# A change to a kernel

A Trainium2 kernel in raw Bass. Each change is traced through the code before it is run; then its result is given, and at the end why.

## The inputs

From the reference program:

~~~python
kernel_name = 'mk_gnn_ffn_d1_gnn_r8_f9ee32'
~~~

The reference program's inputs, by name, type and shape:

~~~text
x: float32 [6250, 256]
src: int32 [200000]
dst: int32 [200000]
edge_type_16: int32 [200000]
L0_gnn_relvectors: float32 [16, 256]
L0_gnn_w_ih: float32 [768, 256]
L0_gnn_w_hh: float32 [768, 256]
L0_gnn_b_ih: float32 [768]
L0_gnn_b_hh: float32 [768]
L0_ffn_Wg: float32 [256, 8]
L0_ffn_bg: float32 [8]
L0_ffn_W1: float32 [8, 256, 512]
L0_ffn_b1: float32 [8, 512]
L0_ffn_W2: float32 [8, 512, 256]
L0_ffn_b2: float32 [8, 256]
~~~

## The kernel

This version passes the check below. Parts that the changes do not touch are left out, as marked.

~~~python
from contextlib import ExitStack
from math import ceil, floor, sqrt
import numpy as np
import concourse.bass as bass
from concourse import mybir
F32 = mybir.dt.float32
BF16 = mybir.dt.bfloat16
F16 = mybir.dt.float16
F32R = mybir.dt.float32r
I32 = mybir.dt.int32
I16 = mybir.dt.int16
U8 = mybir.dt.uint8
U32 = mybir.dt.uint32
ALU = mybir.AluOpType
ACT = mybir.ActivationFunctionType
AX = mybir.AxisListType.X
ds = bass.ds
N, D, E, R = 6250, 256, 200000, 16
NE, H = 8, 512
KT = D // 128
HS = H // 128
EPS = 1e-5
UP = 2048.0
DOWN = 1.0 / UP
BIG = 1.0e6
CH = 128
GC = 4
GE = GC * CH
GROUPS = 392
RT = -(-GROUPS // 128)
WIN = 48
STEP_G = 2
# ... lines 33 to 39 stand in the diff
IDXR = 8
LEAD = 4
STEPS = GROUPS // STEP_G
# ... lines 43 to 49 stand in the diff
GMAX = max(z[4] for z in ZONES)
IOTA = HI * AWX
MERGE = 256
ROWS_IN = 3
SUB = 125
T = 2 * SUB
TILES = N // T
LN_ROWS = 48
LN_J = 8
LN_CH = LN_ROWS // LN_J
# ... lines 60 to 67 stand in the diff
LIVE = 3 * T
LAPS = (N - 1) // LIVE
BANDS = 5
BT = TILES // BANDS
TB = 256
RS = 6528
BLOCKS = (2 * N + NE * (TB - 1)) // TB
XR = 6
PADS = TB
WCH = 1024
WJOBS = 16
def edge_groups():
    out = []
    for first, end, k, aw, _ in reversed(ZONES):
        out += [(row, c, k, aw) for row in range(end - 1, first - 1, -1) for c in range(GC - k, -1, -k)]
    return out
def edge_batches():
    out, at = [], 0
    for first, end, k, aw, size in reversed(ZONES):
        n = (end - first) * GC // k
        assert n % size == 0 and size * aw <= 128 and first % 2 == 0
        out += [(at + m * size, size, aw) for m in range(n // size)]
        at += n
    return out
GROUPED = edge_groups()
BATCHED = edge_batches()
BATCHES = len(BATCHED)
BATCH_OF = [b for b, (_, size, _) in enumerate(BATCHED) for _ in range(size)]
LAST_OF = [first + size - 1 for first, size, _ in BATCHED]
def node_at(edge):
    return N * (min(max(edge, 0), E) / E) ** 2
def merge_start(b):
    return int(node_at(GE * GROUPED[LAST_OF[b]][0] - SLACK))
HEADC = max(T * (BOUNDARY + 1), max(merge_start(b) for b in range(BATCHES)) + MERGE)
RING0 = HEADC
ACOLS = HEADC + LIVE + WIN
assert HEAD % 2 == 0
def edges_to(t):
    p = sqrt(T * t / N)
    return E * p, 6 * sqrt(E * p * (1 - p)) + 100
def plan():
    cost = np.cumsum([k * 0.5 + 0.09 * aw for _, _, k, aw in GROUPED])
    half = [int((c - 1e-9) / cost[-1] * FREE_FROM) for c in cost]
    piece_at, added_at = {}, []
    for b in range(BATCHES):
        first = half[LAST_OF[b]] + 1
        end = half[BATCHED[b + 2][0]] if b + 2 < BATCHES else first + 4
        assert end > first
        for n in range(end - first):
            piece_at[first + n] = (b, n, end - first)
        added_at.append(end + 4)
    ready = []
    for t in range(TILES):
        at = 0
        if t >= BOUNDARY:
            row = GROUPS if t == TILES - 1 else min(GROUPS, ceil(sum(edges_to(t + 1)) / GE))
            at = max(at, row - HEAD + 1)
# ... lines 125 to 129 left out
    order, begin, h, left = [], [], WJOBS, list(range(TILES))
    while left:
        can = [t for t in left if ready[t] <= h + 2]
        if can and (not begin or h >= begin[-1] + SPACE):
# ... lines 134 to 142 left out
ENDS = max(BEGIN[-1] + 14, HALVES + 4)
# ... lines 144 to 178 left out
def limits():
    lo, hi = np.zeros(RT * 128), np.full(RT * 128, 4.0 * N)
    for row in range(HEAD, GROUPS):
        read = [t for t, h in zip(ORDER, READ) if h < row - HEAD + 2 and t >= BOUNDARY]
# ... lines 183 to 193 left out
def shape_constants():
    ident = np.eye(128, dtype=np.float32)
    ramp = np.tile(np.concatenate([np.arange(WIN), np.arange(R), np.zeros(128 * len(WIDTHS))]).astype(np.float32), (128, 1))
    for n, aw in enumerate(WIDTHS):
        ramp[:, WIN + R + 128 * n:WIN + R + 128 * (n + 1)] = np.arange(128)[None, :] // aw == np.arange(128)[:, None]
# ... lines 199 to 201 left out
    tail = row >= HEAD
# ... lines 203 to 220 left out
def gnn_ffn_kernel(nc, x, src, dst, etype, rel, w_ih, w_hh, b_ih, b_hh, Wg, bg, W1, b1, W2, b2,
                   c_ident, c_ramp, c_cols, c_half, out):
    h_dram = nc.dram_tensor("h_table", [N, PD], F16).ap()
    w_dram = nc.dram_tensor("w_parts", [NE, 128, 4 * WCH], F16).ap()
# ... lines 225 to 227 left out
    with ExitStack() as ctx:
        def sb(name, shape, dt=F32):
            return ctx.enter_context(nc.sbuf_tensor(name, shape, dt))
        def sem(name):
            return ctx.enter_context(nc.semaphore(name))
        ident = sb("ident", [128, 128])
        ident16 = sb("ident16", [128, 128], F16)
        ramp = sb("ramp", [128, WIN + R])
        twice = sb("twice", [128, 2 * IOTA], F16)
# ... lines 237 to 241 left out
        tri = sb("tri", [128, 256], F16)
        rowc = sb("rowc", [128, NROWC])
        rels = sb("rels", [128, PARTS, D], BF16)
        wg = sb("wg", [128, KT, NE])
        wg3 = sb("wg3", [128, KT, PARTS, NE], BF16)
# ... lines 247 to 263 left out
        src_t = sb("src_t", [128, GROUPS * GC], I16)
        dst_t = sb("dst_t", [128, GROUPS * GC], I16)
        typ_t = sb("typ_t", [128, GROUPS * GC], U8)
        base_i = sb("base_i", [1, GROUPS - HEAD], I32)
# ... lines 268 to 279 left out
        rstd = sb("rstd", [128, 2, LN_J])
        nmr = sb("nmr", [128, 2, LN_J])
        idx = sb("idx", [128, IDXR, SC], I32)
        onehot = sb("onehot", [128, 2, SC, WIN], F16)
        onetype = sb("onetype", [128, 2, FULL], F16)
        cts = sb("cts", [128, STEP_G * WIN], F16)
        ramp_w = sb("ramp_w", [128, WIN])
        with ExitStack() as third:
            def late(name, shape, dt=F32):
                return third.enter_context(nc.sbuf_tensor(name, shape, dt))
            w_all = late("w_all", [128, NE, 4 * WCH], F16)
            late("w_gap", [128, (HI * PD + 2 * HIS * 128 - NE * 4 * WCH) // 2])
            late("w_gap2", [128, 4 * WCH])
            xrows = late("xrows", [128, XR, 2, D + 1])
            gT = late("gT", [128, 2, HS, TB])
            gh = late("gh", [128, 2, HS, TB], F16)
            gl = late("gl", [128, 2, HS, TB], F16)
            xh = late("xh", [128, 2, KT, TB], F16)
            xl = late("xl", [128, 2, KT, TB], F16)
            yo = late("yo", [128, 2, 2, D])
            b2bc = late("b2bc", [128, NE, D])
            b1cur = late("b1cur", [128, 2, HS])
            le = late("le", [1, BLOCKS, NE])
            len_ = late("len", [1, BLOCKS, NE])
            brow = late("brow", [1, 8, BLOCKS])
            firsts = late("firsts", [1, 2 * BLOCKS], I32)
            brow_i = late("brow_i", [1, 2 * BLOCKS], I32)
            tab = late("tab", [1, 2 * BLOCKS], I32)
            nb = late("nb", [1, 8 * NE])
            nb_i = late("nb_i", [1, 2 * NE], I32)
        with ExitStack() as first:
            def early(name, shape, dt=F32):
                return first.enter_context(nc.sbuf_tensor(name, shape, dt))
            early("h_place", [128, HI * PD], F16)
            nat = early("nat", [128, 3, RT, GE])
            tmin = early("tmin", [128, GE])
            wnat = early("wnat", [128, 2, 6, D])
            ones = early("ones", [128, 128])
            bias_rows = early("bias_rows", [44, 128])
            early("xc_gap", [128, (HI * PD + 2 * HIS * 128 + RING_G * GC * PD) // 2 - HI * PD // 2 - 3 * RT * GE - GE - 12 * D - 256])
            xc = early("xc", [128, XB, LN_J, D])
            lap_is = early("lap_is", [128, RT * GC, LAPS])
            lap = early("lap", [128, RT, GC])
            viol = early("viol", [128, 3, RT * GC])
            cmax = early("cmax", [128, RT, GC])
            cmin = early("cmin", [128, RT, GC])
            max2 = early("max2", [128, RT, 2])
            max4 = early("max4", [128, RT])
            base4 = early("base4", [128, RT, GC])
        hs = sb("hs", [128, HI, PD], F16)
        amat = sb("amat", [128, 2, HIS, 128], F16)
        ring = sb("ring", [128, RING_G, GC, PD], F16)
# ... lines 332 to 341 stand in the diff
        x2h = sb("x2h", [128, KT, T], F16)
        x2l = sb("x2l", [128, KT, T], F16)
        raw = sb("raw", [128, WCH])
        parts = sb("parts", [128, 2, WCH], F16)
        scores = sb("scores", [SUB, 2, NE])
        top = sb("top", [SUB, 2, 8])
        topi = sb("topi", [SUB, 2, 8], U32)
        topf = sb("topf", [SUB, 2, 8])
        m12 = sb("m12", [SUB, 2, 2, NE])
        mask = sb("mask", [SUB, 2, NE], F16)
        pos = sb("pos", [SUB, 2, NE])
        prod = sb("prod", [SUB, 2, 2, NE])
        slot_f = sb("slot_f", [SUB, 4])
        slots = sb("slots", [SUB, 2, 4], I32)
        with ExitStack() as keys:
            slo_i = keys.enter_context(nc.sbuf_tensor("slo_i", [128, HEAD * GC], I16))
        lone = sb("lone", [128, ROWS_IN, 2 * 2 * 128], F16)
        cone = sb("cone", [128, ROWS_IN, 2 * 2 * IOTA], F16)
# ... lines 360 to 366 stand in the diff
        s_h = sb("s_h", [128, D], F32R)
        s_l = sb("s_l", [128, D], F32R)
        mergem = sb("mergem", [128, MERGE], F32R)
        wih_h = sb("wih_h", [128, KT, 3 * D], F32R)
        wih_l = sb("wih_l", [128, KT, 3 * D], F32R)
        whh_h = sb("whh_h", [128, KT, 3 * D], F32R)
# ... lines 373 to 379 stand in the diff
            s_viol s_violb s_natd s_base s_based s_tr s_dst_out s_tr_out s_flag s_bias s_zero s_small s_init
            s_head
            idx_ready onehots counts_done cts_ready agg_done acc_added
            a_ready a_used a_windows a_group a_moved a_cons a_high a_low a_merged a_added s_groups s_slots
            g_idx g_type g_onehot g_counts g_cts g_agg g_half g_added g_ramp
            h_loaded x_loaded x_stored h_trans hT_ready h_l_ready red_ready hn_done hn_ready r_done r_ready rhn_ready
            z_done z_ready in_done pre_n n_ready gru_ready gru_trans x1_ready var_ready std_ready x2n_ready x2_trans
            x2h_ready x2l_ready scores_done mask_ready ranks_done slots_ready
            raw_loaded w_maxed w_tops w_trans w_diag w_spread w_scales w_high w_low w_stored w_loaded
            head_free tab_ready late_loaded
            tx_done xh_ready xl_ready w1_ready l1_done gelu_done g_high g_low l2_done y_out firsts_ready
            out_written dve_chain late_chain
        """.split()
        (s_const, s_ones, s_pads, s_wnat, s_weights, s_rel, s_ln_var, s_ln_std, s_ln_coef, s_ln_h, s_part1, s_rest1, s_natf,
         s_viol, s_violb, s_natd, s_base, s_based, s_tr, s_dst_out, s_tr_out, s_flag, s_bias, s_zero, s_small, s_init,
         s_head,
         idx_ready, onehots, counts_done, cts_ready, agg_done, acc_added,
         a_ready, a_used, a_windows, a_group, a_moved, a_cons, a_high, a_low, a_merged, a_added, s_groups, s_slots,
         g_idx, g_type, g_onehot, g_counts, g_cts, g_agg, g_half, g_added, g_ramp,
         h_loaded, x_loaded, x_stored, h_trans, hT_ready, h_l_ready, red_ready, hn_done, hn_ready, r_done, r_ready, rhn_ready,
         z_done, z_ready, in_done, pre_n, n_ready, gru_ready, gru_trans, x1_ready, var_ready, std_ready, x2n_ready, x2_trans,
         x2h_ready, x2l_ready, scores_done, mask_ready, ranks_done, slots_ready,
         raw_loaded, w_maxed, w_tops, w_trans, w_diag, w_spread, w_scales, w_high, w_low, w_stored, w_loaded,
         head_free, tab_ready, late_loaded,
         tx_done, xh_ready, xl_ready, w1_ready, l1_done, gelu_done, g_high, g_low, l2_done, y_out, firsts_ready,
         out_written, dve_chain, late_chain) = [sem(n) for n in names]
        s_nat = [sem(f"s_nat{n}") for n in range(3)]
        s_xc = [sem(f"s_xc{c}") for c in range(XB)]
        s_hst = [sem(f"s_hst{c}") for c in range(LN_CH + 1)]
        gathered = [sem(f"gathered{r}") for r in range(RING_G)]
# ... lines 410 to 415 stand in the diff
        def types_of(buf, k):
            return buf[:, k, 0:SC * R].rearrange("p (s r) -> p s r", r=R)
        def types_full(buf, k, j):
            return buf[:, k, j * R:j * R + 128]
        def chunk_pairs(buf, row, size):
            return buf[:, (HEAD - 1 - row) % ROWS_IN, 0:4 * size].rearrange("p (m i t) -> p m i t", m=2, t=2)
        def chunk_rows(c):
            return (128, LN_J) if c < LN_CH else (LN_REST, 1)
        def paths(eng, fast, general):
            eng.wait_ge(s_flag, 1)
            bad = eng.value_load(flag[0:1, 0:1], min_val=0, max_val=4 * RT * GC * 128)
            with eng.If(bad < 1):
                fast()
            with eng.Else():
                general()
            eng.end_ifs()
        def zone_batches():
            at = 0
            for first, end, k, aw, size in ZONES:
                n = (end - first) * GC // (k * size)
                yield first, end, k, aw, size, slice(at, at + n)
                at += n
        def in_tail(t):
            return RING0 + (T * t) % LIVE
        def pass1_at(h):
            return h - 3 if 3 <= h <= WJOBS + 2 else None
        block = ctx.enter_context(nc.Block())
        @block.sync
        def _(sp):
            def load_chunk(c):
                if c < LN_CH:
                    rows = x[c * LN_J * 128:(c + 1) * LN_J * 128, :].rearrange("(j p) d -> p j d", p=128)
                    sp.dma_start(xc[:, c % XB, :, :], rows).then_inc(s_xc[c % XB], 16)
                else:
                    sp.dma_start(xc[0:LN_REST, c % XB, 0, :], x[128 * LN_ROWS:N, :]).then_inc(s_xc[c % XB], 16)
            load_chunk(0)
            load_chunk(1)
            sp.dma_start(to_slots[:, :, :], c_ramp[0:GMAX, WIN + R:].rearrange("p (w s) -> p w s", s=128)).then_inc(s_const, 16)
            for to, a in ((ident, c_ident), (ramp, c_ramp[:, 0:WIN + R]), (twice, c_half[:, 0:2 * IOTA]), (cols, c_cols[:, 0:NCOL])):
                sp.dma_start(to[:, :], a).then_inc(s_const, 16)
            rows = RT - 1
            whole = E // GE - rows * 128
            left = E - (rows * 128 + whole) * GE
            for n, a in enumerate((dst, src, etype)):
                sp.dma_start(nat_i[:, n, 0:rows, :],
                             a[0:rows * 128 * GE].rearrange("(r p e) -> p r e", p=128, e=GE)).then_inc(s_nat[n], 16)
                if n == 0:
                    sp.wait_ge(s_pads, 1)
                at = rows * 128 * GE
                sp.dma_start(nat_i[0:whole, n, rows, :],
                             a[at:at + whole * GE].rearrange("(p e) -> p e", e=GE)).then_inc(s_nat[n], 16)
                at += whole * GE
# ... lines 468 to 476 left out
            sp.dma_start(rel_raw, rel).then_inc(s_rel, 16)
# ... lines 478 to 497 left out
            tail = base_dram.rearrange("(n k) -> n k", k=GC)[HEAD:GROUPS, 0:1]
# ... lines 499 to 567 left out
        def _(pool):
# ... lines 569 to 582 left out
            def scatter(i):
                pool.wait_ge(slots_ready, i + 1)
# ... lines 585 to 629 left out
        def _(act):
            def out_table(q):
# ... lines 632 to 634 left out
                o = (src_t, typ_t)[n][:, r * 128 * GC:(r * 128 + g) * GC].rearrange("p (g j) -> p g j", j=GC)
# ... lines 636 to 700 left out
            def gate_z(i):
                act.wait_ge(z_done, i + 1)
                for m in range(KT):
                    ins = nc.scalar.activation(zT[:, m, :], P[6][:, m * T:(m + 1) * T], ACT.Tanh, bias=half_rz[:, 2 + m:3 + m], scale=0.5)
# ... lines 705 to 796 left out
        def _(dve):
# ... lines 798 to 803 left out
            nc.vector.memset(tone[:, :, SC * R:FULL], 0.0)
            nc.vector.memset(onetype[:, :, SC * R:FULL], 0.0)
# ... lines 806 to 884 left out
            def small_weights():
                dve.wait_ge(s_rel, 16)
                link(nc.vector.tensor_scalar(rel_rest, rel_raw, UP, None, ALU.mult))
                for part in range(PARTS):
                    link(nc.vector.tensor_copy(rels[0:R, part, :], rel_rest))
                    if part + 1 < PARTS:
                        link(nc.vector.tensor_tensor(rel_rest, rel_rest, rels[0:R, part, :], ALU.subtract))
# ... lines 892 to 938 left out
            def lay_indices(n):
                col = (HEAD + STEP_G * n) * GC
                nc.vector.tensor_copy(idx[:, n % IDXR, :], src_t[:, col:col + SC]).then_inc(idx_ready, 1)
            def build(n):
                col = (HEAD + STEP_G * n) * GC
# ... lines 944 to 946 left out
                nc.vector.tensor_tensor(types_of(onetype, n % 2),
                                        typ_t[:, col:col + SC].unsqueeze(2).to_broadcast([128, SC, R]),
                                        ramp[:, WIN:WIN + R].unsqueeze(1).to_broadcast([128, SC, R]), ALU.is_equal).then_inc(onehots, 1)
# ... lines 950 to 954 left out
            def add_sums(n):
                for g in range(STEP_G):
# ... lines 957 to 961 left out
                    got = P[0][:, 0:KT * STEP_G * WIN].rearrange("p (k g n) -> p k g n", k=KT, g=STEP_G)[:, :, g, :]
                    nc.vector.tensor_tensor(w, got, w, ALU.add).then_inc(acc_added, 1)
            def head_keys():
                n = HEAD * GC
                link(nc.vector.tensor_scalar(slo_i[:, :], src_t[:, 0:n], 127, None, ALU.bitwise_and))
                nc.vector.tensor_copy(slo[:, :], slo_i[:, :])
                link(nc.vector.tensor_tensor(comb[:, :], src_t[:, 0:n], slo_i[:, :], ALU.subtract))
# ... lines 969 to 971 left out
                for first, end, k, aw, size, c in zone_batches():
                    r = slice(GC * first, GC * end)
                    ins = nc.vector.scalar_tensor_tensor(comb[:, r], comb[:, r], aw / 128.0, dst_t[:, r], ALU.mult, ALU.add)
# ... lines 975 to 978 left out
            def head_windows(pair, aw):
                col = SC * (HEAD // 2 - 1 - pair)
                if pair >= 2:
                    last = max(g for g in range(len(GROUPED)) if HEAD // 2 - 1 - GROUPED[g][0] // 2 <= pair - 2)
# ... lines 983 to 986 left out
                nc.vector.tensor_tensor(types_of(tone, pair % 2),
                                        typ_t[:, col:col + SC].unsqueeze(2).to_broadcast([128, SC, R]),
                                        ramp[:, WIN:WIN + R].unsqueeze(1).to_broadcast([128, SC, R]), ALU.is_equal).then_inc(a_windows, 1)
# ... lines 990 to 995 left out
            def head_build(g):
# ... lines 997 to 999 left out
                if row % 2 == 1:
                    head_windows(HEAD // 2 - 1 - row // 2, aw)
                n = HEAD - 1 - row
                if n >= ROWS_IN:
                    dve.wait_ge(a_used, GC * (n - ROWS_IN + 1))
                equal_to(lone, slo, row, 128)
                equal_to(cone, comb, row, HI * aw).then_inc(a_ready, 1)
# ... lines 1007 to 1014 left out
            def head_add(b):
# ... lines 1016 to 1022 left out
                got = P[1 + 3 * (b % 2)][:, :].rearrange("p (k n) -> p k n", k=KT)
                nc.vector.tensor_tensor(w, got, w, ALU.add).then_inc(a_added, 1)
# ... lines 1025 to 1044 left out
                    link(nc.vector.tensor_tensor(first, over, first, ALU.add))
                    link(nc.vector.memset(over, 0.0))
                if t == BOUNDARY:
                    here = acc[:, :, T * t:T * t + T]
                    link(nc.vector.tensor_tensor(here, acc[:, :, ring_at:ring_at + T], here, ALU.add))
                take_sums(i, T * t if t <= BOUNDARY else ring_at, ring_at if t >= BOUNDARY else None)
            def low_h(i):
                dve.wait_ge(hT_ready, i + 1)
                nc.vector.scalar_tensor_tensor(h_l[:, :, :].rearrange("p k t -> p (k t)"), P[6][:, 0:KT * T], DOWN,
                                               h_h[:, :, :].rearrange("p k t -> p (k t)"), ALU.mult, ALU.subtract).then_inc(h_l_ready, 1)
            def add_rhn(i):
                dve.wait_ge(r_ready, i + 1)
                dve.wait_ge(hn_ready, i + 1)
                nc.vector.scalar_tensor_tensor(oT[:, :, :], rT[:, :, :], 1.0, oT[:, :, :], ALU.add, ALU.mult).then_inc(rhn_ready, 1)
            def add_in(i):
                dve.wait_ge(rhn_ready, i + 1)
                dve.wait_ge(in_done, i + 1)
                flat_o = oT[:, :, :].rearrange("p m t -> p (m t)")
                nc.vector.scalar_tensor_tensor(flat_o, flat_o, 0.5, P[7][:, 0:KT * T], ALU.mult, ALU.add).then_inc(pre_n, 1)
            def blend(i):
                dve.wait_ge(n_ready, i + 1)
                link(nc.vector.tensor_tensor(oT[:, :, :], h_h[:, :, :], rT[:, :, :], ALU.subtract))
                link(nc.vector.tensor_tensor(oT[:, :, :], oT[:, :, :], h_l[:, :, :], ALU.add))
                dve.wait_ge(z_ready, i + 1)
                link(nc.vector.scalar_tensor_tensor(oT[:, :, :], zT[:, :, :], 1.0, oT[:, :, :], ALU.add, ALU.mult))
                nc.vector.scalar_tensor_tensor(oT[:, :, :], oT[:, :, :], 0.5, rT[:, :, :], ALU.mult, ALU.add).then_inc(gru_ready, 1)
            def residual(i):
                dve.wait_ge(gru_trans, i + 1)
                dve.wait_ge(x_loaded, 16 * (i + 1))
                x1f = x1[:, :, :].rearrange("p j d -> p (j d)")
                nc.vector.tensor_tensor(x1f, P[5][0:SUB, :], x1f, ALU.add).then_inc(x1_ready, 1)
                dve.wait_ge(x1_ready, i + 1)
                for j in range(2):
                    ins = nc.vector.bn_stats(st[0:SUB, j, :], x1[:, j, :])
                link(ins)
                for j in range(2):
                    ins = nc.vector.bn_aggr(mv[0:SUB, 0, j, :], st[0:SUB, j, :])
                link(ins)
                nc.vector.tensor_scalar_add(var[0:SUB, 0, 0:2], mv[0:SUB, 0, 0:2, 1], EPS).then_inc(var_ready, 1)
            def second_norm(i, t):
                dve.wait_ge(std_ready, i + 1)
                if i >= 2:
                    dve.wait_ge(scattered[i % 2], 64 * (i // 2))
                link(nc.vector.reciprocal(rstd[0:SUB, 0, 0:2], std[0:SUB, 0, 0:2]))
                nc.vector.tensor_scalar(xrow[:, i % 2, :, D:D + 1].bitcast(I32), tok[0:SUB, :].unsqueeze(2), float(T * t), None, ALU.add)
                for j in range(2):
                    ins = nc.vector.tensor_scalar(xrow[:, i % 2, j, 0:D], x1[:, j, :], mv[0:SUB, 0, j, 0:1], rstd[0:SUB, 0, j:j + 1],
                                                  ALU.subtract, ALU.mult)
                ins.then_inc(x2n_ready, 1)
            def low_x2(i):
                dve.wait_ge(x2h_ready, i + 1)
                nc.vector.tensor_tensor(x2l[:, :, :].rearrange("p k t -> p (k t)"), P[5][:, 0:KT * T],
# ... lines 1097 to 1103 stand in the diff
                for j in range(2):
                    ins = nc.vector.max(top[:, j, :], scores[:, j, :])
                link(ins)
                for j in range(2):
                    ins = nc.vector.max_index(topi[:, j, :], top[:, j, :], scores[:, j, :])
                link(ins)
                link(nc.vector.tensor_copy(topf[:, :, :], topi[:, :, :]))
                for c in range(2):
                    ins = nc.vector.tensor_tensor(m12[:, c, :, :], ramp[0:SUB, 0:NE].unsqueeze(1).to_broadcast([SUB, 2, NE]),
                                                  topf[:, :, c:c + 1].to_broadcast([SUB, 2, NE]), ALU.is_equal)
                link(ins)
# ... lines 1115 to 1121 stand in the diff
                link(nc.vector.tensor_reduce(slot_f[:, :], prod[:, :, :, :].rearrange("p c j e -> p (c j) e"), AX, ALU.add))
                nc.vector.tensor_copy(slots[:, i % 2, :], slot_f[:, :]).then_inc(slots_ready, 1)
            def weight_max(job):
                dve.wait_ge(raw_loaded, 16 * (job + 1))
                nc.vector.tensor_reduce(wmax[:, job:job + 1], raw[:, :], AX, ALU.max, apply_absolute_value=True).then_inc(w_maxed, 1)
            def weight_tops():
                dve.wait_ge(w_maxed, WJOBS)
                nc.vector.tensor_reduce(wtops[:, 0:1], wmax[:, 0:NE], AX, ALU.max)
                nc.vector.tensor_reduce(wtops[:, 1:2], wmax[:, NE:WJOBS], AX, ALU.max)
                nc.vector.tensor_reduce(wtops[:, 2:3], bias[:, 0:32], AX, ALU.max, apply_absolute_value=True).then_inc(w_tops, 1)
            def weight_diag():
                dve.wait_ge(w_trans, 1)
                link(nc.vector.tensor_reduce(wtop[:, :], P[5][0:3, 0:128], AX, ALU.max))
                link(nc.vector.tensor_scalar(wtop[:, :], wtop[:, :], 2.0 ** -60, None, ALU.max))
                link(nc.vector.tensor_scalar(wtop[:, :].bitcast(I32), wtop[:, :].bitcast(I32), 0x7F800000, None, ALU.bitwise_and))
                nc.vector.tensor_scalar(wdiag[:, :], ident[0:3, 0:3], wtop[:, 0:1], None, ALU.mult).then_inc(w_diag, 1)
            def weight_scales():
                dve.wait_ge(w_spread, 1)
                link(nc.vector.tensor_copy(wpow[:, :], P[5][:, 0:3]))
                nc.vector.tensor_scalar(gbound[:, 0:1], wpow[:, 0:1], 1024.0, None, ALU.mult)
                link(nc.vector.tensor_scalar(gbound[:, 1:2], wpow[:, 2:3], 4.0, None, ALU.mult))
                link(nc.vector.tensor_tensor(gbound[:, 2:3], gbound[:, 0:1], gbound[:, 1:2], ALU.max))
                nc.vector.reciprocal(gbound[:, 3:4], gbound[:, 2:3])
                link(nc.vector.reciprocal(gbound[:, 0:2], wpow[:, 0:2]))
                nc.vector.tensor_scalar(s1_up, gbound[:, 0:1], 2.0 ** 14, None, ALU.mult)
                nc.vector.tensor_scalar(s2_up, gbound[:, 1:2], 2.0 ** 14, None, ALU.mult)
                nc.vector.tensor_scalar(z_down, wpow[:, 0:1], DOWN * 2.0 ** -14, None, ALU.mult)
                nc.vector.tensor_scalar(g_up, gbound[:, 3:4], 2.0 ** 15, None, ALU.mult)
                link(nc.vector.tensor_tensor(y_down, wpow[:, 1:2], gbound[:, 2:3], ALU.mult))
                nc.vector.tensor_scalar(y_down, y_down, 2.0 ** -29, None, ALU.mult).then_inc(w_scales, 1)
                dve.wait_ge(w_scales, 1)
            def low_weights(job):
                dve.wait_ge(w_high, job + 1)
                nc.vector.scalar_tensor_tensor(parts[:, 1, :], raw[:, :], (s1_up, s2_up)[job // NE], parts[:, 0, :],
                                               ALU.mult, ALU.subtract).then_inc(w_low, 1)
            before_paths = count[0]
            def fast():
                for n in range(LEAD):
                    lay_indices(n)
                build(0)
                small_weights()
                head_keys()
                for h in range(ENDS):
                    n, s = divmod(h, 2)
                    if s == 0 and 1 <= n <= NS:
                        add_sums(n - 1)
                    if s == 0 and n < NS:
                        if n + 1 < NS:
                            build(n + 1)
                        if n + LEAD < NS:
                            lay_indices(n + LEAD)
                    mine = groups_of(h)
# ... lines 1174 to 1215 left out
            def general():
# ... lines 1217 to 1225 left out
                def window(v, s, n_ramp, column):
# ... lines 1227 to 1234 left out
                    for g in range(STEP_G):
                        if g:
                            dve.wait_ge(g_half, v + 1)
                        got = P[0][:, 0:KT * STEP_G * WIN].rearrange("p (k g n) -> p k g n", k=KT, g=STEP_G)[:, :, g, :]
                        nc.vector.tensor_tensor(win, got, win, ALU.add).then_inc((g_half, g_added)[g], 1)
                    dve.wait_ge(g_added, v + 1)
                for b in range(BANDS):
                    runs = RUNS[b]
                    per_step = BW + len(runs)
                    with dve.Fori(0, STEPS // RING_S) as q:
                        dve.nop(nofuse=True)
                        nc.vector.tensor_copy(idx[:, 0:RING_S, :].rearrange("p r c -> p (r c)"),
                                              src_t[:, ds(q * (RING_S * SC), RING_S * SC)]).then_inc(g_idx, 1)
                        with dve.Fori(0, RING_S) as r:
                            s = q * RING_S + r
                            nc.vector.tensor_tensor(types_of(onetype, 0),
                                                    typ_t[:, ds(s * SC, SC)].unsqueeze(2).to_broadcast([128, SC, R]),
                                                    ramp[:, WIN:WIN + R].unsqueeze(1).to_broadcast([128, SC, R]), ALU.is_equal).then_inc(g_type, 1)
# ... lines 1253 to 1294 left out
            def tables():
                first, lower, blocks = rowc[0:1, 0:NE], rowc[0:1, NE:NE + NE * NE], rowc[0:1, NE + NE * NE:NROWC]
                lower = lower.rearrange("p (a b) -> p a b", a=NE)
                dve.wait_ge(slots_ready, TILES)
# ... lines 1299 to 1375 left out
        def _(pe):
# ... lines 1377 to 1406 left out
            def relations():
                for part in range(PARTS):
# ... lines 1409 to 1442 left out
            def chunk_of(g):
                row, c, k, aw = GROUPED[g]
                pair = HEAD // 2 - 1 - row // 2
                at = GC * (row % 2) + c
                return pair, at, k, aw, row, c
            def head_burst(groups):
# ... lines 1449 to 1454 left out
                pe.wait_ge(a_ready, HEAD - row)
                for g in groups:
                    pair, at, k, aw, row, c = chunk_of(g)
                    src_of, dst_of = chunk_pairs(lone, row, 128), chunk_pairs(cone, row, HI * aw)
# ... lines 1459 to 1468 left out
            def head_piece(b, n, pieces, m, of):
# ... lines 1470 to 1473 left out
                        pe.wait_ge(a_added, b - 1)
                both = P[1 + 3 * (b % 2)][0:used, :]
                to = P[1 + 3 * (b % 2)][0:used, 0:D]
                for hi in range(HI * (n * of + m) // (pieces * of), HI * (n * of + m + 1) // (pieces * of)):
                    nc.tensor.matmul(both, amat[:, b % 2, hi, 0:used], hs[:, hi, :], start=(hi == 0), stop=False)
                if n == pieces - 1 and m == of - 1:
                    for part in range(PARTS):
                        ins = nc.tensor.matmul(to, amat[:, b % 2, HI, 0:used], rels[:, part, :], start=False, stop=(part == PARTS - 1))
                    ins.then_inc(a_cons, 1)
            def merge(b):
                pe.wait_ge(a_low, b + 1)
                used = BATCHED[b][1] * BATCHED[b][2]
                for f in range(KT):
                    to = P[1 + 3 * (b % 2)][:, f * MERGE:(f + 1) * MERGE]
                    nc.tensor.matmul(to, s_h[0:used, f * 128:(f + 1) * 128], mergem[0:used, :], start=True, stop=False)
                    ins = nc.tensor.matmul(to, s_l[0:used, f * 128:(f + 1) * 128], mergem[0:used, :], start=False, stop=True)
                ins.then_inc(a_merged, 1)
            def transpose_h(i):
                pe.wait_ge(h_loaded, 16 * (i + 1))
                if i:
                    pe.wait_ge(z_ready, i)
                for k in range(KT):
                    for j in range(2):
                        at = k * T + j * SUB
                        for part in range(2):
                            ins = nc.tensor.matmul(P[6][:, at:at + SUB], h_in[:, j, part * D + k * 128:part * D + (k + 1) * 128],
                                                   ident16[0:SUB, 0:SUB], start=(part == 0), stop=(part == 1))
                ins.then_inc(h_trans, 1)
            def gate(to_bank, row, which):
                halves = {"h": ((whh_h, h_h), (whh_h, h_l), (whh_l, h_h)),
                          "x": ((wih_h, red_h), (wih_h, red_l), (wih_l, red_h))}
                for m in range(KT):
                    to = to_bank[:, m * T:(m + 1) * T]
                    ops = [(a, b, k) for w in which for k in range(KT) for a, b in halves[w]]
                    for n, (a, b, k) in enumerate(ops):
                        ins = nc.tensor.matmul(to, a[:, k, row + m * 128:row + (m + 1) * 128], b[:, k, :],
                                               start=(n == 0), stop=(n == len(ops) - 1))
                return ins
            def gate_hn(i):
                pe.wait_ge(h_l_ready, i + 1)
                if i:
                    pe.wait_ge(pre_n, i)
                gate(P[7], 2 * D, "h").then_inc(hn_done, 1)
            def gate_r(i):
                pe.wait_ge(red_ready, i + 1)
                gate(P[6], 0, "hx").then_inc(r_done, 1)
            def gate_in(i):
                pe.wait_ge(hn_ready, i + 1)
                gate(P[7], 2 * D, "x").then_inc(in_done, 1)
            def gate_z(i):
                pe.wait_ge(r_ready, i + 1)
                gate(P[6], D, "hx").then_inc(z_done, 1)
# ... lines 1526 to 1532 stand in the diff
                        ins = nc.tensor.transpose(P[5][0:SUB, at:at + 128], oT[:, k, j * SUB:(j + 1) * SUB], ident[:, :])
                ins.then_inc(gru_trans, 1)
            def transpose_x2(i):
                pe.wait_ge(x2n_ready, i + 1)
                for k in range(KT):
                    for j in range(2):
                        at = k * T + j * SUB
                        ins = nc.tensor.transpose(P[5][:, at:at + SUB], xrow[:, i % 2, j, k * 128:(k + 1) * 128], ident[0:SUB, 0:SUB])
# ... lines 1541 to 1550 stand in the diff
                pe.wait_ge(mask_ready, i + 1)
# ... lines 1552 to 1558 stand in the diff
                pe.wait_ge(w_tops, 1)
                nc.tensor.transpose(P[5][0:3, 0:128], wtops[:, :], ident[:, :]).then_inc(w_trans, 1)
            def weight_spread():
                pe.wait_ge(w_diag, 1)
                nc.tensor.matmul(P[5][:, 0:3], ones3[:, :], wdiag[:, :], start=True, stop=True).then_inc(w_spread, 1)
            def fast():
                pe.wait_ge(s_small, 1)
                pe.wait_ge(s_groups, 16 * (len(ZONES) + 1) + 1)
                for first, end, k, aw, size, c in zone_batches():
                    ins = nc.tensor.matmul(P[4][:, c], to_slots[0:size, WIDTHS.index(aw), :], group_f[0:size, c], start=True, stop=True)
                ins.then_inc(s_slots, 1)
                next_counts(0)
                for h in range(ENDS):
                    n, s = divmod(h, 2)
                    bursts = bursts_of(h)
                    for i in stage_of(h, 0):
                        transpose_h(i)
                    for i in stage_of(h, 6):
                        transpose_gru(i)
                    if bursts:
                        head_burst(bursts[0])
                    if s == 0 and n < NS:
                        sums(n)
                    for i in stage_of(h, 2):
                        gate_r(i)
                    for i in stage_of(h, 3):
                        gate_in(i)
                    for i in stage_of(h, 3):
                        gate_z(i)
                    for i in stage_of(h, 10):
                        score(i)
                    of = max(len(bursts), 1)
                    for m in range(of):
                        if h in PIECE_AT:
                            head_piece(*PIECE_AT[h], m, of)
                        if m + 1 < len(bursts):
                            head_burst(bursts[m + 1])
                    for i in stage_of(h, 1):
                        gate_hn(i)
                    for i in stage_of(h, 8):
                        transpose_x2(i)
                    for i in stage_of(h, 11):
                        rank(i)
                    if s == 1 and n + 1 < NS:
                        next_counts(n + 1)
                    if h + 2 in ADDED_AT:
                        merge(ADDED_AT.index(h + 2))
                    if h == WJOBS + 3:
                        weight_transpose()
                    if h == WJOBS + 4:
                        weight_spread()
                    if h == max(PIECE_AT):
                        pe.wait_ge(a_cons, BATCHES)
# ... lines 1612 to 1645 left out
            def turn(b):
# ... lines 1647 to 1649 left out
                else:
                    pe.wait_ge(slots_ready, TILES)
# ... lines 1652 to 1715 left out
~~~

## The check

Each version is built for the chip and then run in the instruction-level simulator with its race detector on. The run must end, and the outputs must be finite and agree with the reference within bounds. A version can fail by a data race, a semaphore race, a deadlock, NaN or inf, wrong values, a read of memory that it has not written, or a refusal by the build. The simulator fills memory that was never written with NaN and refuses most reads of bytes that still belong to an earlier tile.

## Change 1, to the kernel above

~~~diff
--- before.py
+++ after.py
@@ -33,7 +33,7 @@
 SC = STEP_G * GC
 PARTS = 3
 PD = 2 * D
-HEAD = 210
+HEAD = 234
 NS = (GROUPS - HEAD) // STEP_G
 RING_S = 2
 RING_G = RING_S * STEP_G
@@ -43,7 +43,7 @@
 HI = 49
 HIS = HI + 1
 ZONES = [(0, 32, 4, 4, 32), (32, 60, 2, 4, 28), (60, 100, 2, 6, 20), (100, 150, 1, 5, 25), (150, 192, 1, 6, 21),
-         (192, HEAD, 1, 7, 18)]
+         (192, 210, 1, 7, 18), (210, HEAD, 1, 8, 16)]
 WIDTHS = sorted({z[3] for z in ZONES})
 AWX = WIDTHS[-1]
 FULL = SC * R + 128 - R
@@ -60,8 +60,8 @@
 LN_REST = N - 128 * LN_ROWS
 XB = 4
 HALVES = 2 * NS
-FREE_FROM = HALVES - 28
-SPACE = 6
+FREE_FROM = HALVES - 14
+SPACE = 5
 PIECES = 3
 SLACK = 2000
 BOUNDARY = int(N * (GE * HEAD / E) ** 2) // T
@@ -332,10 +332,11 @@
         h_in = sb("h_in", [SUB, 2, PD], F16)
         h_h = sb("h_h", [128, KT, T], F32R)
         h_l = sb("h_l", [128, KT, T], F32R)
+        with ExitStack() as gates:
+            zT = gates.enter_context(nc.sbuf_tensor("zT", [128, KT, T], F32))
         red_h = sb("red_h", [128, KT, T], F32R)
         red_l = sb("red_l", [128, KT, T], F32R)
         rT = sb("rT", [128, KT, T])
-        zT = sb("zT", [128, KT, T])
         oT = sb("oT", [128, KT, T])
         x1 = sb("x1", [SUB, 2, D])
         xrow = sb("xrow", [SUB, 2, 2, D + 1])
@@ -360,7 +361,6 @@
         wone = sb("wone", [128, 2, SC, AWX], F16)
         tone = sb("tone", [128, 2, FULL], F16)
         slo = sb("slo", [128, HEAD * GC], F16)
-        comb = sb("comb", [128, HEAD * GC], F16)
         acc = sb("acc", [128, KT, ACOLS])
         with ExitStack() as early:
             to_slots = early.enter_context(nc.sbuf_tensor("to_slots", [GMAX, len(WIDTHS), 128], F32))
@@ -373,7 +373,8 @@
         whh_l = sb("whh_l", [128, KT, 3 * D], F32R)
         pads = c_cols[:, NCOL + NROWC:].rearrange("p (j q) -> p j q", j=2)
         nat_i = nat[:, :, :, :].bitcast(I32)
-        rel_raw, rel_rest = comb[0:R, 0:2 * D].bitcast(F32), slo[0:R, 0:2 * D].bitcast(F32)
+        comb = src_t[:, 0:HEAD * GC].bitcast(F16)
+        rel_raw, rel_rest = lone[0:R, 0, :].bitcast(F32), lone[0:R, 1, :].bitcast(F32)
         P = [ctx.enter_context(nc.psum_tensor(f"P{b}", [128, 512], F32)) for b in range(8)]
         names = """
             s_const s_ones s_pads s_wnat s_weights s_rel s_ln_var s_ln_std s_ln_coef s_ln_h s_part1 s_rest1 s_natf
@@ -410,6 +411,7 @@
         scattered = [sem(f"scattered{n}") for n in range(2)]
         x_in = [sem(f"x_in{n}") for n in range(XR)]
         y_added = [sem(f"y_added{n}") for n in range(2)]
+        SCORES, RANKS = 352, 352 + 2 * PARTS * NE
         def table_whole(eng):
             for c in range(LN_CH + 1):
                 eng.wait_ge(s_hst[c], 16)
@@ -1097,7 +1099,7 @@
                                         x2h[:, :, :].rearrange("p k t -> p (k t)"), ALU.subtract).then_inc(x2l_ready, 1)
             def choose(i):
                 dve.wait_ge(scores_done, i + 1)
-                by = P[5][0:SUB, 0:2 * PARTS * NE].rearrange("p (j a e) -> p j a e", j=2, a=PARTS)
+                by = P[0][0:SUB, SCORES:SCORES + 2 * PARTS * NE].rearrange("p (j a e) -> p j a e", j=2, a=PARTS)
                 link(nc.vector.tensor_tensor(scores[:, :, :], by[:, :, 2, :], bgb[0:SUB, :].rearrange("p (j e) -> p j e", j=2), ALU.add))
                 link(nc.vector.tensor_tensor(scores[:, :, :], by[:, :, 1, :], scores[:, :, :], ALU.add))
                 link(nc.vector.tensor_tensor(scores[:, :, :], by[:, :, 0, :], scores[:, :, :], ALU.add))
@@ -1115,7 +1117,7 @@
                 nc.vector.tensor_tensor(mask[:, :, :], m12[:, 0, :, :], m12[:, 1, :, :], ALU.add).then_inc(mask_ready, 1)
             def number(i):
                 dve.wait_ge(ranks_done, i + 1)
-                got = P[5][0:SUB, 64:64 + 3 * NE].rearrange("p (j e) -> p j e", j=3)
+                got = P[0][0:SUB, RANKS:RANKS + 3 * NE].rearrange("p (j e) -> p j e", j=3)
                 link(nc.vector.tensor_tensor(pos[:, :, :], got[:, 0:2, :], carry[0:SUB, :].unsqueeze(1).to_broadcast([SUB, 2, NE]), ALU.add))
                 nc.vector.tensor_tensor(carry[0:SUB, :], got[:, 2, :], carry[0:SUB, :], ALU.add)
                 link(nc.vector.tensor_tensor(prod[:, :, :, :], m12[:, :, :, :], pos[:, :, :].unsqueeze(1).to_broadcast([SUB, 2, 2, NE]), ALU.mult))
@@ -1526,7 +1528,7 @@
             def transpose_gru(i):
                 pe.wait_ge(gru_ready, i + 1)
                 if i:
-                    pe.wait_ge(slots_ready, i)
+                    pe.wait_ge(x2l_ready, i)
                 for j in range(2):
                     for k in range(KT):
                         at = j * D + k * 128
@@ -1541,10 +1543,12 @@
                 ins.then_inc(x2_trans, 1)
             def score(i):
                 pe.wait_ge(x2l_ready, i + 1)
+                if i:
+                    pe.wait_ge(slots_ready, i)
                 for j in range(2):
                     ops = [(a, k) for k in range(KT) for a in (x2h, x2l)]
                     for n, (a, k) in enumerate(ops):
-                        ins = nc.tensor.matmul(P[5][0:SUB, j * PARTS * NE:(j + 1) * PARTS * NE], a[:, k, j * SUB:(j + 1) * SUB],
+                        ins = nc.tensor.matmul(P[0][0:SUB, SCORES + j * PARTS * NE:SCORES + (j + 1) * PARTS * NE], a[:, k, j * SUB:(j + 1) * SUB],
                                                wg3[:, k, :, :].rearrange("p a e -> p (a e)"), start=(n == 0), stop=(n == len(ops) - 1))
                 ins.then_inc(scores_done, 1)
             def rank(i):
@@ -1552,7 +1556,7 @@
                 above, every = tri[0:SUB, 0:SUB], tri[0:SUB, 128:128 + SUB]
                 for n, ops in enumerate((((above, 0),), ((above, 1), (every, 0)), ((every, 0), (every, 1)))):
                     for m, (a, j) in enumerate(ops):
-                        ins = nc.tensor.matmul(P[5][0:SUB, 64 + n * NE:64 + (n + 1) * NE], a, mask[:, j, :],
+                        ins = nc.tensor.matmul(P[0][0:SUB, RANKS + n * NE:RANKS + (n + 1) * NE], a, mask[:, j, :],
                                                start=(m == 0), stop=(m == len(ops) - 1))
                 ins.then_inc(ranks_done, 1)
             def weight_transpose():
~~~

### Trace

1. Hunks in order.
 - HEAD goes from 210 to 234. NS and the `lone`/`cone` key columns follow.
 - ZONES gains (210, 234, 1, 8, 16), so WIDTHS and AWX change.
 - FREE_FROM = HALVES - 14, SPACE = 5.
 - `zT` moves into a closed stack `gates`, ahead of `red_h`.
 - `comb` loses its own buffer and becomes a view of `src_t`.
 - `rel_raw` and `rel_rest` move from `comb`/`slo` to `lone` rows 0 and 1.
 - SCORES = 352 and RANKS = 400 are added. `choose`, `number`, `score` and `rank` move from bank P[5] to P[0].
 - `transpose_gru` now waits on `x2l_ready`. `score` gains a wait on `slots_ready`.

2. Constants. (392-234)/2 gives NS = 79 and HALVES = 158. The new zone has 24·4 = 96 chunks, 96 % 16 = 0, 16·8 = 128 ≤ 128, and first = 210 is even, so the assertions in `edge_batches` hold. WIDTHS = {4,5,6,7,8}, AWX = 8, IOTA = 392. BOUNDARY: 6250·(119808/200000)² ≈ 2242, // 250 = 8. The last merge start is about 2149, so HEADC ≈ 2405 against about 1978 before. `acc` grows by about 3.4 KB per partition, while `zT` (2000 B) and the old `comb` (1680 B) go. The full total cannot be formed from the printed lines.

3. `comb` over `src_t`. Does anything need the old indices of columns 0..935 afterwards? `head_keys` first writes `slo_i` from `src_t` with a link. It then writes `comb = src_t - slo_i` at equal element width, each element over its own source. `lay_indices` reads from `col = (HEAD + STEP_G * n) * GC` ≥ 936, past the view. The general path never calls `head_keys` in the printed lines. Closed by that column start.

4. `zT` over `red_h`. Both are [128, 2, 250] of 4 bytes, so they coincide. ACT writes `zT` after `act.wait_ge(z_done, i + 1)`. By then the PE has completed `gate_r`, `gate_in` and `gate_z`, the readers of `red_h`; matmuls complete in program order, as the Trainium skill's TensorE page states. The remaining edge is the next tile's `red_h` write against `blend(i)` reading `zT`. The writer of `red_h` is left out, so no finding is drawn.

5. `rel_raw` in `lone`: who else owns those bytes? The addresses must be laid out, because the stack `first` closes before `hs` and its tensors share the region from `hs` on. Per partition, `hs` is 49·512·2 = 50176, `amat` 2·50·128·2 = 25600, `ring` 4·4·512·2 = 16384, in all 92160 bytes. On the early side, the gap makes everything before `xc` equal (25088+12800+8192)/2 = 23040 words = 92160 bytes. So `xc` starts exactly where `h_in` starts. Call this offset 0.

6. Early tensors from 0:
 - `xc` 4·8·256·4 = 32768 bytes, to 32768.
 - `lap_is`: RT = 4, LAPS = 6249 // 750 = 8, so 4·4·8·4 = 512 bytes, to 33280.
 - `lap` 64 bytes to 33344; `viol` 192 bytes to 33536; `cmax` to 33600; `cmin` to 33664.
 - `max2` 32, `max4` 16 and `base4` 64, to about 33776.

7. Lasting tensors from 0, after the change. `zT` now costs nothing.
 - `h_in` 2048.
 - `h_h`, `h_l`, `red_h`, `red_l`, `rT`, `oT`: 6·2000, to 14048.
 - `x1` 2048, to 16096; `xrow` 2·2·257·4 = 4112, to 20208.
 - `x2h`, `x2l` 4000, to 24208; `raw` 4096, to 28304; `parts` 4096, to 32400.
 - `scores`, `top`, `topi`, `topf` 256; `m12` 128; `mask` 32; `pos` 64; `prod` 128; `slot_f` 16; `slots` 32: 656 in all, to 33056.
 
 So `lone` begins at about 33056. If each size rounds up to 32 bytes it begins at about 33216. Row 0 of `lone`, which is `rel_raw`, is 1024 bytes and ends at 34080 to 34240.

8. Does it meet the early tensors? [33056, 34080) covers the end of `lap_is` and all of `lap`, `viol`, `cmax`, `cmin`, `max2`, `max4` and `base4`. With rounding, [33216, 34240) still covers the last 64 bytes of `lap_is` and the rest. Partitions 0..15 are shared, since `rel_raw` is `lone[0:R, 0, :]`. Before the change `zT` pushed `lone` 2000 bytes higher, to about 35056, above the early tensors, and `rel_raw` sat in `comb`, further still. Both halves of the change are needed for the clash.

9. Is the load ordered against those tensors? `sp.dma_start(rel_raw, rel).then_inc(s_rel, 16)` follows the `nat` loads on SP, well before SP reaches the `base_dram` tail load. The violation, lap and base work derives from `nat` and ends in `base4`, then `base_dram`. The only printed wait on `s_rel` is `dve.wait_ge(s_rel, 16)` in `small_weights`, called inside `fast()`, after the preprocessing. That wait orders the reader of `rel_raw`. It does not order earlier writes of `lap`, `viol` or `base4`. SP lines 468 to 476 are left out, but no hunk adds a wait there for the new home. A DMA write and compute writes or reads of the same bytes are then unordered. If the load lands first, `rel_raw` is overwritten; if it lands in between, `viol` or `base4` is damaged.

10. `slo_i` over `lone`. It is 936·2 = 1872 bytes, overlying `rel_raw` and `rel_rest`. `small_weights` ends each read with `link` before `head_keys` writes. Closed by those links, if `link` waits as its use suggests.

11. P[0] columns. The sums use 0..191. Scores use 352..399 and ranks 400..423, so the new regions are disjoint. The bank is shared, though. In `choose` DVE reads P[0] while PE may proceed to `sums` or `next_counts`. `score(i)` waits for `slots_ready` of i-1, which protects scores and ranks. The Trainium skill's PSUM page says that two engines on one bank and quadrant collide even at different columns. Whether `sums(n)` targets P[0] while `choose` is active depends on left-out waits, but `add_sums` reads its result from P[0], and no printed wait of PE on `mask_ready` precedes it except in `rank`. This is a second, possible fault of the same class.

12. New waits. `transpose_gru(i)` at stage 6 waits for `x2l_ready` of i-1. `transpose_x2` of that tile is at stage 8, at most half b_i+3 with a spacing of 5, so it is issued earlier. `score(i)` at b_i+10 waits for `number(i-1)`, whose `rank` is at most at b_i+6. No cycle appears.

13. Weighing. The overlap of the `rel_raw` load with the early `lap`/`viol`/`base4` bytes follows from byte sums, and no printed wait orders the two. It is met first, in the preprocessing. The shared bank P[0] comes later and is less certain. The forecast is a data race. The reservation is the unseen SP lines before the load.

Verdict before the run: it fails with a data race (chance of passing: 23 in 100).

### Result

The version failed with a data race.

~~~text
RaceCondition: Single-core race (core 0)
WRITE(lone) without proper synchronization with prior op WRITE(xc) that updates s_xc3 to 16, but this WRITE only waited on s_xc3 >= 0. Both are SDMA packets (numbered per (queue, engine) ring, over the whole run, in the order their producers registered them): prior is packets on HWDGE queue of SP (qSPDynamicHW) engines 0,1,2,3,4,5,6,7,8,9,10,11,12,13,14,15 (#14 on engine 0); current is packets on HWDGE queue of SP (qSPDynamicHW) engines 0,1,2,3,4,5,6,7,8,9,10,11,12,13,14,15 (#23 on engine 0): the two DMAs spray these bytes over their engines differently (or the simulator does not know which en [cut]
Prior Instruction I-67 :  SP DMACopy out=[dt.float32@xc_set+6144:[[8192, 128], [256, 8], [1, 256]]] in=[dt.float32@in_x_dram_set+786432:[[256, 128], [32768, 8], [1, 256]]] queue=qSPDynamicHW mode=Copy oob_is_err=True cce_op=AluOpType.bypass single_packet=False ant_dge_precooked=True  update:S[s_xc3]+=16
Current Instruction I-76 :  SP DMACopy out=[dt.float32@lone_set:[[768, 16], [1, 256]]] in=[dt.float32@in_L0_gnn_relvectors_dram_set:[[256, 16], [1, 256]]] queue=qSPDynamicHW mode=Copy oob_is_err=True cce_op=AluOpType.bypass single_packet=False ant_dge_precooked=True  update:S[s_rel]+=16
~~~

## Trying a fix

Steps 5 and 8 of the trace look in the right place, but step 7 misses the buffer. It counts 4000 bytes for `x2h` and `x2l`; as F16 [128, 2, 250] they take 1000 each, so `lone` begins near 31056 from the start of `xc`, not 33056. The message's prior write, I-67, fills `xc` from word 6144, byte 24576, to 32768, and raises `s_xc3` to 16. The current write, I-76, is the `rel_raw` load into row 0 of `lone`, 31056 to 32080, with `s_xc3` awaited only at 0. Both are on the SP queue, which does not order two writes. The changed `rel_raw` line set it off, helped by the move of `zT`. One repair is a home past the early tensors, which end near 33776. `cone`, after the 3072 bytes of `lone`, begins near 34128; its rows also keep `rel_rest` off `xc` and `lap_is`. Waiting for chunk 3 alone would leave its readers unordered.

~~~diff
--- before.py
+++ after.py
@@ -375,5 +375,5 @@
         nat_i = nat[:, :, :, :].bitcast(I32)
         comb = src_t[:, 0:HEAD * GC].bitcast(F16)
-        rel_raw, rel_rest = lone[0:R, 0, :].bitcast(F32), lone[0:R, 1, :].bitcast(F32)
+        rel_raw, rel_rest = cone[0:R, 0, 0:2 * D].bitcast(F32), cone[0:R, 1, 0:2 * D].bitcast(F32)
         P = [ctx.enter_context(nc.psum_tensor(f"P{b}", [128, 512], F32)) for b in range(8)]
         names = """
~~~

Both views take 1024 of the 3136 bytes in a row of `cone` and lie past the early tensors, so the load no longer meets `xc`. `small_weights` reads them before `head_build` fills `cone`, and no space is added. The risks are `slo_i` and `lone`, which now overlie the end of `xc` and rest on left-out waits for its readers, the shared bank P[0], and `zT` over `red_h`. A pass is somewhat more likely than not. Chance of passing: 64 in 100.

The patched version failed with a data race.

~~~text
PsumBankConflict: PSUM bank conflict (core 0): DVE READ(P0) and the earlier PE WRITE(P0) both use PSUM bank 0, partitions 0-31, and nothing orders them: the earlier instruction is PE instruction #1527 and engine DVE is only synchronized with PE instructions through #1519. Two engines may not access one 2048-byte PSUM bank within the same 32-partition quadrant at the same time, reads included and whether or not their bytes overlap (here partitions 0-124 on PE and 0-127 on DVE): the bank is one single-ported RAM per partition and the hardware does not arbitrate. On trn2 the NEFF runs to completion and NRT reports TRAINIUM_NC_ERROR_TYPE_PSUM_COLLISION (NRT_EXEC_COMPLETED_WITH_ERR, code 1004), a colliding read can return corrupted data and a colliding Activation or DVE write is mostly dropped; measured for every pairing of a PE write, an Activation read or write and a DVE read or write in one block, clean across quadrants and across banks. Order the two with a semaphore wait, or put them on different banks. (neuron-cc's scheduler fences such pairs, in a pass concourse does not run; Tile 
~~~

### A second try, on top of the first

The first fault is gone: no race on `xc` shows, and one that it hid now does, the shared bank of step 11 of the trace. DVE reads P0 over partitions 0-127, which fits `add_sums`; PE instruction #1527 wrote partitions 0-124, the SUB rows of `score` or `rank`, and DVE is synchronized only through #1519. The message is cut. The moves of `score`, `rank`, `choose` and `number` to P[0] set it off. Waits there would have to order both directions between left-out DVE stages. P[5] already carries this tile's transposes, so one wait suffices: `transpose_gru` on `slots_ready`, as before. But with SPACE = 5 the next tile's `transpose_gru` comes in half b+11, ahead of this tile's `rank` in that half, and that wait would deadlock. With 6 it follows in half b+12. So the bank, that wait and SPACE go back together.

~~~diff
--- before.py
+++ after.py
@@ -62,5 +62,5 @@
 HALVES = 2 * NS
 FREE_FROM = HALVES - 14
-SPACE = 5
+SPACE = 6
 PIECES = 3
 SLACK = 2000
@@ -1100,5 +1100,5 @@
             def choose(i):
                 dve.wait_ge(scores_done, i + 1)
-                by = P[0][0:SUB, SCORES:SCORES + 2 * PARTS * NE].rearrange("p (j a e) -> p j a e", j=2, a=PARTS)
+                by = P[5][0:SUB, SCORES:SCORES + 2 * PARTS * NE].rearrange("p (j a e) -> p j a e", j=2, a=PARTS)
                 link(nc.vector.tensor_tensor(scores[:, :, :], by[:, :, 2, :], bgb[0:SUB, :].rearrange("p (j e) -> p j e", j=2), ALU.add))
                 link(nc.vector.tensor_tensor(scores[:, :, :], by[:, :, 1, :], scores[:, :, :], ALU.add))
@@ -1118,5 +1118,5 @@
             def number(i):
                 dve.wait_ge(ranks_done, i + 1)
-                got = P[0][0:SUB, RANKS:RANKS + 3 * NE].rearrange("p (j e) -> p j e", j=3)
+                got = P[5][0:SUB, RANKS:RANKS + 3 * NE].rearrange("p (j e) -> p j e", j=3)
                 link(nc.vector.tensor_tensor(pos[:, :, :], got[:, 0:2, :], carry[0:SUB, :].unsqueeze(1).to_broadcast([SUB, 2, NE]), ALU.add))
                 nc.vector.tensor_tensor(carry[0:SUB, :], got[:, 2, :], carry[0:SUB, :], ALU.add)
@@ -1529,5 +1529,5 @@
                 pe.wait_ge(gru_ready, i + 1)
                 if i:
-                    pe.wait_ge(x2l_ready, i)
+                    pe.wait_ge(slots_ready, i)
                 for j in range(2):
                     for k in range(KT):
@@ -1549,5 +1549,5 @@
                     ops = [(a, k) for k in range(KT) for a in (x2h, x2l)]
                     for n, (a, k) in enumerate(ops):
-                        ins = nc.tensor.matmul(P[0][0:SUB, SCORES + j * PARTS * NE:SCORES + (j + 1) * PARTS * NE], a[:, k, j * SUB:(j + 1) * SUB],
+                        ins = nc.tensor.matmul(P[5][0:SUB, SCORES + j * PARTS * NE:SCORES + (j + 1) * PARTS * NE], a[:, k, j * SUB:(j + 1) * SUB],
                                                wg3[:, k, :, :].rearrange("p a e -> p (a e)"), start=(n == 0), stop=(n == len(ops) - 1))
                 ins.then_inc(scores_done, 1)
@@ -1557,5 +1557,5 @@
                 for n, ops in enumerate((((above, 0),), ((above, 1), (every, 0)), ((every, 0), (every, 1)))):
                     for m, (a, j) in enumerate(ops):
-                        ins = nc.tensor.matmul(P[0][0:SUB, RANKS + n * NE:RANKS + (n + 1) * NE], a, mask[:, j, :],
+                        ins = nc.tensor.matmul(P[5][0:SUB, RANKS + n * NE:RANKS + (n + 1) * NE], a, mask[:, j, :],
                                                start=(m == 0), stop=(m == len(ops) - 1))
                 ins.then_inc(ranks_done, 1)
~~~

The scores and ranks leave P[0], and on P[5] these writes wait for the last read: `score` on `x2l_ready`, `rank` on `mask_ready`, the next `transpose_gru` on `slots_ready`. No space is added. The risk is the plan: 25 tiles six halves apart begin no sooner than half 160 against HALVES = 158, so an assertion in a left-out line or a later read of the `acc` ring could fail. Three tiles of ring leave room, so a pass is likelier than not. Chance of passing: 71 in 100.

The patched version passed the check.

The passing run bears out both faults and the patch cures them; the patched version was not run on a chip. It gives up the P[0] placement and SPACE = 5, not the larger HEAD, FREE_FROM or the buffer savings. Try 1 accepts step 8, whose tensors are wrong: the clash is with `xc`. The half numbers of try 2 rest on `stage_of`, left out. Fences around P[0] are the other place, untried.

## Why change 1 failed

Two DMAs on one queue are not ordered as writes; a wait on the first one's completion semaphore orders them, as the message and the Trainium skill's DMA page have it. A chip would be harmed too. The relation rows can land over x rows not yet normalised, or the chunk can land over them. In the first kernel `rel_raw` lay in `comb`, higher than the early tensors.

The second fault has another rule, from the Trainium skill's PSUM page: two engines may not be in one bank and quadrant at once, even at disjoint columns. Disjoint columns therefore did not make P[0] safe for the scores and ranks. In the first kernel they lay in P[5], away from the sums, and `transpose_gru` waited on `slots_ready` before the bank was written again.

The trace in hindsight. The forecast was right, but by a partly wrong cause: step 5 opened the right overlap, then the sum placed it on the wrong tensors.

Step 7: "`x2h`, `x2l` 4000, to 24208" is false. They are F16, 2·1000 bytes, to 22208, and every later offset in that step is 2000 too high.

Step 8: "[33056, 34080) covers the end of `lap_is`" is false of `rel_raw`, which ends inside `xc`. `lone` before the change was at 33056, not "about 35056", so it was not "above the early tensors". "Both halves of the change are needed for the clash" is false for the pair named there: with `zT` still in place, row 0 of `lone` would be [33056, 34080), over `lap`, `viol` and `base4`. It holds only for the clash with `xc`.

Steps 9 and 13 rest on the same wrong pair: the load shares no bytes with `lap`, `viol` or `base4`.

Step 2: "The last merge start is about 2149, so HEADC ≈ 2405 against about 1978 before" is false, though the verdict does not rest on it. The first batch has 16 chunks and so ends at row 230, which gives a merge start of 2093 and HEADC = 2349. Before the change T * (BOUNDARY + 1) = 2000 was the larger term. So `acc` grows by 349·8 = 2792 bytes per partition, not "about 3.4 KB".

Steps 4 and 9 lean on left-out lines. The doubt of step 11 about the shared P[0] was right: the second run failed on it, once the first fault was gone.

To carry over. When a DMA target moves into a buffer that overlays tensors of a closed stack, add up both sides in bytes with each dtype's size, then look for an order after every earlier DMA into or out of the same bytes, such as a wait on its semaphore, and after every earlier engine access to them. When work moves to another PSUM bank, look for an order between engines over the whole bank in every quadrant that both touch, not over columns.
